# A change to a kernel

A Trainium2 kernel in Tile. Each change is traced through the code before it is run; then its result is given, and at the end why.

## The inputs

From the reference program:

~~~python
kernel_name = 'mk_seq_preln_d1_jaxref_r4_b75da5'
~~~

The reference program's inputs, by name, type and shape:

~~~text
L0_attn_x: float32 [4, 2048, 256]
L0_attn_Wq: float32 [256, 256]
L0_attn_bq: float32 [256]
L0_attn_Wk: float32 [256, 256]
L0_attn_bk: float32 [256]
L0_attn_Wv: float32 [256, 256]
L0_attn_bv: float32 [256]
L0_attn_Wo: float32 [256, 256]
L0_attn_bo: float32 [256]
L0_attn_prior_lambda: float32 []
L0_ffn_wqkv: float32 [2, 256, 1536]
L0_ffn_q_scale: float32 [2, 64]
L0_ffn_k_scale: float32 [2, 64]
L0_ffn_wo: float32 [2, 512, 256]
L0_ffn_ln_g: float32 [2, 256]
L0_ffn_ln_b: float32 [2, 256]
L0_ffn_w1: float32 [2, 256, 1364]
L0_ffn_b1: float32 [2, 1364]
L0_ffn_w2: float32 [2, 682, 256]
L0_ffn_b2: float32 [2, 256]
~~~

## The kernel

This version passes the check below. Parts that the changes do not touch are left out, as marked.

~~~python
from contextlib import ExitStack
from functools import partial
import numpy as np
import concourse.bass as bass
import concourse.tile as tile
from concourse import mybir
from concourse._compat import with_exitstack
F32 = mybir.dt.float32
F32R = mybir.dt.float32r
BF16 = mybir.dt.bfloat16
AF = mybir.ActivationFunctionType
ALU = mybir.AluOpType
AX = mybir.AxisListType
PSUM = bass.MemoryType.PSUM
DRAM = bass.MemoryType.DRAM
P = 128
D = 256
B, N = 4, 2048
NC = N // P
QT = 512
NQT = N // QT
# ... lines 22 to 37 stand in the diff
HID = 682
FULL = HID // P
TAIL = HID - FULL * P
TB = 64
NB = 2 * FULL + 1
EPS = 1e-5
SLOTS, FETCH_AT = 32, -70
AT = {
    "spread": (-20, -11, -8),
    "product": (-1, 5, 22),
# ... lines 48 to 52 left out
    "parts": (51, 52, 44, 44),
# ... lines 54 to 83 left out
    for at in (0, 2 * P):
# ... lines 85 to 95 left out
def rotary_tables():
    half = np.arange(0, LD, 2, dtype=np.float32)
# ... lines 98 to 104 left out
    out = np.stack([cos * scale, sin * scale, cos / scale, sin / scale], 1).astype(np.float32)
    return np.ascontiguousarray(out.reshape(NC, P, 4, LD // 2).transpose(1, 0, 2, 3))
class Timetable:
    def __init__(self):
        self.runs = {}
        self.slot = 0
    def put(self, slot, piece):
        self.runs.setdefault(slot, []).append(piece)
    def add(self, gen, start, stride=1):
# ... lines 114 to 117 left out
    def run(self, until=None):
        while self.runs and (until is None or self.slot < until):
            for piece in self.runs.pop(self.slot, []):
# ... lines 121 to 144 left out
    out: bass.AP,
):
    nc = tc.nc
    batches = x.shape[0]
    cp = ctx.enter_context(tc.tile_pool(name="const", bufs=1))
    small = ctx.enter_context(tc.tile_pool(name="small", bufs=4))
    dp = ctx.enter_context(tc.tile_pool(name="dram", bufs=1, space=DRAM))
    cst = cp.tile([P, C_BAND], F32, tag="cst", name="cst")
    nc.sync.dma_start(cst, consts[:, :C_BAND])
    mask = cst[:, C_MASK : C_MASK + 3 * P]
# ... lines 155 to 165 stand in the diff
        w["wo"] = [P, 2, 4 * D]
        w["w1"] = [P, 2, 2 * NB * P]
        w["w2"] = [P, 2, (FULL + 1) * D]
        lw.append({key: dp.tile(v, F32, tag=f"{key}{l}", name=f"{key}{l}") for key, v in w.items()})
        b1s.append(cp.tile([P, NB], F32, tag=f"b1{l}", name=f"b1{l}"))
        b2s.append(cp.tile([P, D], F32, tag=f"b2{l}", name=f"b2{l}"))
        tables.append(dp.tile([P, NC, 4, LD], F32, tag=f"td{l}", name=f"td{l}"))
    def prepare_layers(wp, psum):
        def load(dst, src):
            tc.keep_in_program_order(nc.sync.dma_start(dst, src))
        def staged(width, name):
# ... lines 177 to 184 stand in the diff
            )
            yield
            load(dst[:, 0, at : at + width], h.bitcast(F32))
            load(dst[:, 1, at : at + width], low.bitcast(F32))
        for l in range(DEPTH):
            w = lw[l]
            b1 = b1s[l]
            nc.gpsimd.memset(b1, 0.0)
            load(b2s[l], l_b2[l].partition_broadcast(P))
            lb = wp.tile([P, 2, 2], F32, tag="lb", name=f"lb{l}")
            sc = wp.tile([P, 2, LD], F32, tag="sc", name=f"sc{l}")
            load(sc[:, 0], l_qs[l].partition_broadcast(P))
            load(sc[:, 1], l_ks[l].partition_broadcast(P))
            with nc.allow_non_contiguous_dma(reason="bias by partition"):
                load(lb[:, 0], l_g[l].rearrange("(k p) -> p k", p=P))
                load(lb[:, 1], l_b[l].rearrange("(k p) -> p k", p=P))
                for i in range(2):
                    src = l_b1[l, i * HID : (i + 1) * HID]
                    load(
                        b1[:, i * FULL : (i + 1) * FULL],
                        src[: FULL * P].rearrange("(k p) -> p k", p=P),
                    )
                    at = 0 if i else TB
                    load(
                        b1[at : at + TAIL, NB - 1 :], src[FULL * P :].rearrange("(p k) -> p k", k=1)
                    )
            yield
            for i, key in enumerate("qkv"):
                for k in range(2):
# ... lines 214 to 218 left out
                    yield
                    yield from store(s, w[key], k * INNER, name)
                    yield
            for i in range(2):
# ... lines 223 to 227 left out
                yield
                yield from store(s, w["wo"], 2 * i * D, f"wo{l}{i}")
                yield
            half = LD // 2
            for c in range(0, NC, 2):
                rot = staged(8 * LD, f"rot{l}{c}")[:, : 8 * half].rearrange(
# ... lines 234 to 237 left out
                for i in (0, 2):
                    for h in range(2):
                        cols = slice(h * half, (h + 1) * half)
# ... lines 241 to 252 left out
            for k in range(2):
                rows = l_w1[l, k * P : (k + 1) * P, :]
                for at, n in ((0, 3), (3, 2), (FULL, 3), (FULL + 3, 2), (2 * FULL, 1)):
                    name = f"w1{l}{k}{at}"
                    s = staged(n * P, name)
                    if n > 1:
                        i, first = divmod(at, FULL)
                        first = i * HID + first * P
# ... lines 261 to 277 left out
            for i in range(0, FULL + 1, 2):
# ... lines 279 to 289 left out
                yield
                yield from store(s, w["w2"], i * D, name)
                yield
    def inverse_root(dst, var, least, op):
        nc.vector.tensor_scalar(var, var, least, None, op)
        nc.gpsimd.tensor_tensor(dst, var, nhalf[:, : var.shape[1]], ALU.pow)
    def norm_stats(parts, name, pinned=False):
        n = len(parts)
        mv = small.tile([P, n, 2], F32, tag=f"mv{n}", name=f"mv_{name}")
        for i, pieces in enumerate(parts):
            st = small.tile([P, len(pieces), 6], F32, tag=f"st{len(pieces)}", name=f"st_{name}_{i}")
            for j, piece in enumerate(pieces):
                stats = nc.vector.bn_stats(st[:, j, :], piece)
                if pinned:
                    tc.keep_in_program_order(stats)
            nc.vector.bn_aggr(mv[:, i, :], st)
        var = small.tile([P, n], F32, tag=f"var{n}", name=f"var_{name}")
        nc.vector.tensor_copy(var, mv[:, :, 1])
        rstd = small.tile([P, n], F32, tag=f"rstd{n}", name=f"rstd_{name}")
        inverse_root(rstd, var, EPS, ALU.add)
        return mv, rstd
    def evacuate(h, l, ps):
        nc.scalar.copy(h, ps)
        nc.vector.tensor_tensor(l, ps, h.bitcast(F32), ALU.subtract)
    def dense(ps, lefts, rights, last=True, first=True):
        n = len(lefts)
        for k in range(n):
            (lh, ll), (rh, rl) = lefts[k], rights[k]
            for i, (a, c) in enumerate(((lh, rh), (lh, rl), (ll, rh))):
                nc.tensor.matmul(
                    ps, a, c, start=first and k == 0 and i == 0,
                    stop=last and k == n - 1 and i == 2,
                )
    def rows(t):
        return t.rearrange("c p d -> (c p) d")
    def group(t, g):
        return rows(t)[4 * g * P : (4 * g + 4) * P, :].rearrange("(c p) d -> p c d", p=P)
    def kept(key):
        return [
            dp.tile([NC, P, D], F32, tag=f"{key}{b}", name=f"{key}{b}") for b in range(batches)
        ]
    x1s, fs = kept("x1"), [kept(f"f{l}") for l in range(DEPTH)]
    def attention():
        with ExitStack() as es:
# ... lines 334 to 341 stand in the diff
            xp = es.enter_context(tc.tile_pool(name="ax", bufs=2))
            p1 = es.enter_context(tc.tile_pool(name="p1", bufs=P1, space=PSUM))
            p2 = es.enter_context(tc.tile_pool(name="p2", bufs=7 - P1, space=PSUM))
            pacc = es.enter_context(tc.tile_pool(name="pa", bufs=1, space=PSUM))
            def psum(name):
                return p2.tile([P, 512], F32, tag="ps", name=name)
            def load_x(b, g, queue=nc.gpsimd):
                t = xp.tile([P, 4, D], F32, tag="x", name=f"x{b}_{g}")
                queue.dma_start(t, group(x[b].rearrange("(c p) d -> c p d", p=P), g))
                return t
            x_first = hp.tile([P, NC, D], F32, tag="oall", name="x_first")
            def load_first(g):
                nc.sync.dma_start(
                    x_first[:, 4 * g : 4 * g + 4], group(x[0].rearrange("(c p) d -> c p d", p=P), g)
                )
            load_first(0)
            bqk_sb = hp.tile([P, 2, 2], F32, tag="bqk", name="bqk_sb")
            nc.sync.dma_start(bqk_sb, bqk)
            load_first(1)
            w = hp.tile([P, 2, 4, 2, D], F32R, tag="w", name="aw")
            def load_w(i):
                s = op.tile([P, 2, D], F32, tag="o", name=f"ws{i}")
                nc.sync.dma_start(s, wqkvo[i].rearrange("(k p) f -> p k f", p=P))
                scale = 1.0 if i else 0.25
                nc.scalar.activation(w[:, 0, i], s, AF.Copy, scale=scale)
                nc.vector.scalar_tensor_tensor(
                    w[:, 1, i], s, scale, w[:, 0, i].bitcast(F32), ALU.mult, ALU.subtract
                )
            load_w(0)
# ... lines 371 to 400 stand in the diff
                [dp.tile([P, QT], F32, tag=f"sk{m}{g}", name=f"sk{m}{g}") for g in range(NQT)]
                for m in range(2)
            ]
# ... lines 404 to 423 stand in the diff
                ]
                for k in range(2):
                    ps = psum(f"xt_{b}_{g}_{k}")
                    for i in range(4):
# ... lines 428 to 435 stand in the diff
                xT = xts[b, g]
                feats = slice(m * P, (m + 1) * P)
                dense(
                    ps,
# ... lines 440 to 502 stand in the diff
                xT = xts[b, g]
                ps = psum(f"pv_{b}_{c}")
                for i in range(2):
                    tok = slice((2 * pair + i) * P, (2 * pair + i + 1) * P)
                    dense(
                        ps[:, i * D : (i + 1) * D],
# ... lines 509 to 514 stand in the diff
                        bv_sb.rearrange("p (h d) -> p h d", d=HD),
                        ALU.add,
                    )
                yield
            def projections(b, parts):
                for g in range(4):
                    if "first" in parts:
                        yield from normed(b, g)
                        for i in range(2):
                            yield from project_qk(b, i, 0, g)
                    if "second" in parts:
                        for i in range(2):
                            yield from project_qk(b, i, 1, g)
                    if "v" in parts:
                        for pair in range(2):
                            yield from project_v(b, g, pair)
                    if g % 2:
# ... lines 532 to 563 stand in the diff
                return lo - first, hi - first, lo - off, hi - off
            tops, negs = {}, {}
            def by_band(qc, kt):
                at = WIDE + kt * QT - qc * P
                first = WIDE - (REACH - 1)
                return wide[:, at : at + QT] if first - QT < at < first + BAND else None
            mores = {}
            def chunk(u):
                return (u + TURN) % NC
            def apart(u, half):
                return any(by_band(chunk(u), 2 * half + i) is not None for i in range(2))
            def products(u, kt, keys):
                h, qc = u // NC, chunk(u)
                if h not in tops:
                    tops[h] = small.tile([P, NC, 4], F32, tag="tops", name=f"tops_{h}")
# ... lines 579 to 590 stand in the diff
                    nc.vector.tensor_reduce(top, ps, AX.X, ALU.max)
                else:
                    nc.vector.tensor_tensor_reduce(
                        ps, ps, prior, 1.0, LOWEST, ALU.add, ALU.max, top
                    )
# ... lines 596 to 602 stand in the diff
                if apart(u, half):
# ... lines 604 to 610 stand in the diff
                )
# ... lines 612 to 640 stand in the diff
                    nc.vector.tensor_tensor(ps[:, lo:hi], ps[:, lo:hi], band[:, blo:bhi], ALU.add)
            def weights(s, j):
                e = es_[s, j] = ep.tile([P, QT], F32, tag="e", name=f"e_{s}_{j}")
                nc.scalar.activation(e, sums.pop((s, j)), AF.Exp)
            def weigh(s):
                h, kc = divmod(s, NC)
                b, own = divmod(h, NH)
                if kc == 0:
                    accs[h] = pacc.tile([P, QT], F32, tag="acc", name=f"acc_{h}")
                acc = accs[h]
                for j in range(NQT):
                    nc.tensor.matmul(
                        acc[32 * j : 32 * j + 32, :], vs[b % 2][0][:, kc, own * VS : own * VS + 32],
# ... lines 654 to 660 stand in the diff
            def normalize(h):
                b, own = divmod(h, NH)
                if own == 0:
                    o_all[b] = hp.tile([P, NC, D], F32, tag="oall", name=f"oall{b}")
                o = outs.pop(h)
                ps = psum(f"ot_{h}")
                for i in range(4):
                    nc.tensor.transpose(
                        ps[:, i * P : (i + 1) * P], o[:, i * P : (i + 1) * P], ident
                    )
                ps4 = ps.rearrange("p (i j d) -> p j i d", i=4, j=4)
                inv = small.tile([P, NC, 1], F32, tag="inv", name=f"inv_{h}")
                inv4 = inv.rearrange("p (j i) d -> p j i d", j=4)
                nc.vector.reciprocal(inv4, ps4[:, :, :, HD : HD + 1])
                cols = slice(own * HD, (own + 1) * HD)
                o4 = o_all[b][:, :, cols].rearrange("p (j i) d -> p j i d", j=4)
                for j in range(4):
                    nc.vector.tensor_tensor(
                        o4[:, j], ps4[:, j, :, :HD], inv4[:, j].to_broadcast([P, 4, HD]), ALU.mult
                    )
            def residual(b):
                last = b == batches - 1
                queue = nc.sync if last else nc.gpsimd
                x1s_ = {}
                def fetch(g):
                    t = x1s_[g] = load_x(b, g, queue)
                    tc.keep_in_program_order(
                        nc.gpsimd.tensor_tensor(
                            t, t, bo_sb.unsqueeze(1).to_broadcast([P, 4, D]), ALU.add
                        )
                    )
                fetch(0)
                for g in range(4):
                    if last and g == 0:
                        fetch(1)
                    elif not last and g:
                        fetch(g)
                    x1 = x1s_.pop(g)
                    oT = [
                        xp.tile([P, 2, QT], F32R, tag=f"xT{i}", name=f"oT{i}_{b}_{g}", bufs=XT_BUFS)
                        for i in range(2)
                    ]
                    for k in range(2):
                        ps = psum(f"oT_{b}_{g}_{k}")
                        for i in range(4):
                            nc.tensor.transpose(
                                ps[:, i * P : (i + 1) * P],
# ... lines 708 to 714 stand in the diff
                        for n in range(2):
                            tok = slice((i + n) * P, (i + n + 1) * P)
                            dense(
                                ps[:, n * D : (n + 1) * D],
# ... lines 719 to 734 stand in the diff
                            nc.scalar.activation(f[:, i], f[:, i], AF.Copy, scale=rstd[:, i : i + 1])
                        else:
                            nc.gpsimd.tensor_scalar(
                                f[:, i], x1[:, i], neg[:, i : i + 1], rstd[:, i : i + 1],
                                ALU.add, ALU.mult,
                            )
                    queue.dma_start(group(fs[0][b], g), f)
                    if last and g < 2:
                        fetch(g + 2)
            def later(instruction):
                tc.keep_in_program_order(instruction)
            for g in range(5):
# ... lines 747 to 749 left out
                    load_w(2)
                    load_w(3)
                for i in range(2 if g else 0):
                    for _ in project_qk(0, i, 0, g - 1):
                        pass
                if g == 2:
                    for v, by_head in vs:
                        later(nc.gpsimd.memset(by_head[:, :, :, HD : HD + 1], 1.0))
                        later(nc.gpsimd.memset(v[:, :, NH * VS :], 0.0))
# ... lines 759 to 765 stand in the diff
            nc.sync.dma_start(bv_sb, bv.partition_broadcast(P))
            bo_sb = hp.tile([P, D], F32, tag="bo", name="bo_sb")
            nc.sync.dma_start(bo_sb, bo.partition_broadcast(P))
            band = hp.tile([P, BAND], F32, tag="band", name="band")
            nc.sync.dma_start(band, consts[:, C_BAND:])
            nc.vector.tensor_scalar(band, band, lam_sb, None, ALU.mult)
            wide = hp.tile([P, 2 * QT + P], BF16, tag="wide", name="wide")
            first = WIDE - (REACH - 1)
# ... lines 774 to 781 stand in the diff
            fillers.add(projections(0, ("v",)), 0)
            fillers.add(projections(0, ("second",)), SECOND, 2)
            fillers.add(prepare_layers(lp, psum), 24)
            for b in range(batches):
                if b:
                    fillers.add(projections(b, ("first", "second", "v")), (b - 1) * units + PROJECT_AT, STRIDE)
                fillers.add(residual(b), (b + 1) * units + LEAD + 3)
# ... lines 789 to 796 stand in the diff
                order = early + [j for j in tiles if j not in early]
                for step in ORDER:
                    what, i = step[0], int(step[1:] or 0)
                    if what in "de" and t < total:
                        half = int(apart(t, 0)) ^ i
                        if what == "d":
                            right_max(t, half)
                        else:
                            left_max(t, half)
                    elif what == "s" and tiles: score(s, order[i])
                    elif what == "x" and tiles: weights(s, order[i])
                    elif what == "f": fillers.run(t + 1)
                    elif what == "w" and 0 <= s - 1 < total: weigh(s - 1)
                h, at = divmod(t - NC, NC)
                if 0 <= h < batches * NH and at == 0:
                    negate(h)
                if 0 <= h < batches * NH and at == PLACE_AT:
                    place_max(h)
                h, at = divmod(s - NC - 1, NC)
                if 0 <= h < batches * NH and at == 0:
                    normalize(h)
            fillers.run()
    def local_layers():
        with ExitStack() as es:
            def pool(name, bufs, **kwargs):
                return es.enter_context(
                    tc.tile_pool(name=name, bufs=bufs, reuse_waits="tile", **kwargs)
                )
            w1p, tp, fp, wp, w2p = (
# ... lines 826 to 828 left out
            def psum(name):
                banks = pq if name.startswith("qkv_") else pp
                return banks.tile([P, 512], F32, tag="ps", name=name)
            qst = [fp.tile([P, 2, 4, P], F32R, tag=f"q{i}", name=f"lq{i}") for i in range(2)]
            kst = fp.tile([P, 2, 2, 2, 4, P], F32R, tag="k", name="lk")
            own = (slice(0, LD), slice(LD, P))
            ws = {}
            def load(l, keys):
                for key in keys:
                    src = lw[l][key]
                    p = w1p if key in "qkv" else w2p
                    t = p.tile(list(src.shape), F32R, tag=f"w{key}", name=f"w{key}_{l}")
                    read = nc.sync.dma_start(t.bitcast(F32), src)
                    if key not in "qkv":
                        tc.keep_in_program_order(read)
# ... lines 844 to 852 left out
            def fetch(l, b, g):
# ... lines 854 to 858 left out
                first = 4 * g * P - 1
# ... lines 860 to 870 left out
            def low(dst, src, h):
                nc.vector.tensor_tensor(dst, src, h.bitcast(F32), ALU.subtract)
            def project(at, l, b, c):
# ... lines 874 to 876 left out
                def start():
# ... lines 878 to 883 left out
                    for k in range(2):
                        src = shs[l, b, g][:, i, :] if k else fgs[l, b, g][:, i, :P]
# ... lines 886 to 902 left out
                def scale(i):
# ... lines 904 to 910 left out
                    src = m["ps", i].rearrange("p (h d) -> p h d", h=LH)
# ... lines 912 to 944 left out
            def attend(at, l, b, c):
# ... lines 946 to 950 left out
                def turn(i):
                    flat = s["r"][:, i].rearrange("p h d -> p (h d)")
                    ps = psum(f"{'qk'[i]}t_{name}")
                    for pair in range(4):
                        cols = slice(pair * P, (pair + 1) * P)
# ... lines 956 to 974 left out
                width = 2 * P if c else P
# ... lines 976 to 1024 left out
            def gather(at, l, b, c):
# ... lines 1026 to 1028 left out
                ks = (0, 1) if c else (0,)
# ... lines 1030 to 1040 left out
                def copied(pair):
# ... lines 1042 to 1044 left out
                    copy = nc.vector.tensor_copy if pair % 2 else nc.scalar.copy
# ... lines 1046 to 1064 left out
                def high_o():
                    m["oT"] = [
                        wp.tile([P, 4, P], F32R, tag=f"oT{i}", name=f"oT{i}_{name}", bufs=1)
# ... lines 1068 to 1078 left out
                def add():
                    own = fgs[l, b, c // 4][:, c % 4, :]
# ... lines 1081 to 1083 left out
            def glu(at, l, b, g):
# ... lines 1085 to 1101 left out
                def normed(i):
                    if i == 0:
                        m["hn"] = [
                            wp.tile([P, 4, P], F32, tag="gate", name=f"hn{k}_{name}", bufs=FULL + 1)
# ... lines 1106 to 1113 left out
                def turn(k):
                    if k == 0:
                        m["ht"] = [
                            wp.tile([P, 2, QT], F32R, tag=f"gt{i}", name=f"gt{i}_{name}", bufs=1)
# ... lines 1118 to 1272 left out
def kernel(**inputs):
# ... lines 1274 to 1277 left out
    args = [
        nc.dram_tensor(f"in_{k}", v.shape, mybir.dt.from_np(v.dtype), kind="ExternalInput").ap()
        for k, v in arrays.items()
    ]
    args.append(nc.dram_tensor("out_0", (B, N, D), F32, kind="ExternalOutput").ap())
# ... lines 1283 to 1286 left out
~~~

## The check

Each version is built for the chip and then run in the instruction-level simulator with its race detector on. The run must end, and the outputs must be finite and agree with the reference within bounds. A version can fail by a data race, a semaphore race, a deadlock, NaN or inf, wrong values, a read of memory that it has not written, or a refusal by the build. The simulator fills memory that was never written with NaN and refuses most reads of bytes that still belong to an earlier tile. Tile gives a tile its slot at its first write; tiles of one tag take their slots in the order in which the code first writes them, while other ready work may be reordered; a deadlock over slots is found when the kernel is built.

## Change 1, to the kernel above

~~~diff
--- before.py
+++ after.py
@@ -22,16 +22,18 @@
 NH, HD = 16, 16
 VS = HD + 1
 VW = NH * VS + 16
-KS, KM = 6 * HD, 6 * HD + 3
-LEAD = 21
+KS, KM = 3 * HD, 3 * HD + 2
+HALF = P // 2
+LEAD = 20
 PLACE_AT = 1
-PROJECT_AT, STRIDE, XT_BUFS = 60, 3, 4
+LOAD_AT = 7
+PROJECT_AT, STRIDE, XT_BUFS = 40, 1, 4
 REACH = 60
 BAND = P + 2 * (REACH - 1)
 WIDE = QT
 SECOND, TURN = 21, 9
 PART, MORE, P1 = 2, 1, 3
-ORDER = "s0 s3 d0 d1 x3 s1 x0 e1 e0 w f x1 s2 x2".split()
+ORDER = "d0 s0 d1 s3 x3 w x0 e0 s1 e1 s2 x1 f x2".split()
 LOWEST = -3.0e38
 DEPTH, LH, LD = 2, 8, 64
 INNER = LH * LD
@@ -155,11 +157,6 @@
     ident = cst[:, C_ID : C_ID + P]
     nhalf = cp.tile([P, 16], F32, tag="nhalf", name="nhalf")
     nc.gpsimd.memset(nhalf, -0.5)
-    def bf16_parts(eng, dst, src, rest):
-        eng.tensor_copy(dst[0], src)
-        eng.tensor_tensor(rest, src, dst[0], ALU.subtract)
-        eng.tensor_copy(dst[1], rest)
-        eng.tensor_tensor(dst[2], rest, dst[1], ALU.subtract)
     lw, b1s, b2s, tables = [], [], [], []
     for l in range(DEPTH):
         w = {key: [P, 2, 2 * INNER] for key in "qkv"}
@@ -177,8 +174,8 @@
             return wp.tile([P, width], F32, tag="s", name=f"s_{name}")
         def store(s, dst, at, name):
             width = s.shape[1]
-            h = wp.tile([P, width], F32R, tag="h", name=f"h_{name}")
-            low = wp.tile([P, width], F32R, tag="l", name=f"l_{name}")
+            h = wp.tile([P, width], F32R, tag="h", name=f"h_{name}", bufs=1)
+            low = wp.tile([P, width], F32R, tag="l", name=f"l_{name}", bufs=1)
             tc.keep_in_program_order(nc.scalar.copy(h, s))
             tc.keep_in_program_order(
                 nc.gpsimd.tensor_tensor(low, s, h.bitcast(F32), ALU.subtract)
@@ -334,8 +331,7 @@
             lp = es.enter_context(tc.tile_pool(name="lw", bufs=2))
             qp = es.enter_context(tc.tile_pool(name="ap", bufs=2))
             vp = es.enter_context(tc.tile_pool(name="av", bufs=1))
-            ep = es.enter_context(tc.tile_pool(name="ae", bufs=10))
-            sp = es.enter_context(tc.tile_pool(name="as", bufs=3))
+            ep = es.enter_context(tc.tile_pool(name="ae", bufs=9))
             kp = es.enter_context(tc.tile_pool(name="ak", bufs=1))
             op = es.enter_context(tc.tile_pool(name="ao", bufs=2))
             hp = es.enter_context(tc.tile_pool(name="ah", bufs=1))
@@ -371,30 +367,31 @@
             load_w(1)
             load_first(2)
             load_first(3)
-            ident_b = hp.tile([P, P], BF16, tag="idb", name="ident_b")
-            nc.vector.tensor_copy(ident_b, ident)
             lam_sb = hp.tile([P, 1], F32, tag="lam", name="lam_sb")
             nc.sync.dma_start(lam_sb, lam.partition_broadcast(P))
             nc.vector.tensor_scalar(bqk_sb[:, 0, :], bqk_sb[:, 0, :], 0.25, None, ALU.mult)
-            vs, kst = [], []
+            vs = []
             for i in range(2):
                 v = vp.tile([P, NC, VW], F32, tag=f"v{i}", name=f"v{i}")
                 vs.append((v, v[:, :, : NH * VS].rearrange("p c (h d) -> p c h d", d=VS)))
-            kds = [
-                kp.tile([P, N // 2], BF16, tag=f"kd{i}", name=f"kd{i}") for i in range(2)
-            ]
-            for i in range(3):
-                t = kp.tile([P, N], BF16, tag=f"ks{i}", name=f"ks{i}")
-                kst.append(t)
+            kds = kp.tile([P, N // 2], F32R, tag="kd", name="kd")
+            qts, kts = [], []
+            for i in range(2):
+                kt = kp.tile([P, N], F32R, tag=f"ks{i}", name=f"ks{i}")
+                for at in (HALF // 2, HALF + HALF // 2):
+                    nc.gpsimd.memset(kt[at : at + HALF // 2].bitcast(F32), 1.0)
+                kts.append(kt)
+                qt = kp.tile([P, N], F32R, tag=f"qs{i}", name=f"qs{i}")
+                qts.append(qt)
             scratch = [
                 [
-                    [dp.tile([3, P, N], BF16, tag=f"sc{i}{m}{b}", name=f"sc{i}{m}_{b}") for m in range(2)]
+                    [dp.tile([2, P, N], F32, tag=f"sc{i}{m}{b}", name=f"sc{i}{m}_{b}") for m in range(2)]
                     for i in range(2)
                 ]
                 for b in range(batches)
             ]
             scratch_d = [
-                [dp.tile([3, P, N // 2], BF16, tag=f"sd{m}{b}", name=f"sd{m}_{b}") for m in range(2)]
+                [dp.tile([2, P, N // 2], F32, tag=f"sd{m}{b}", name=f"sd{m}_{b}") for m in range(2)]
                 for b in range(batches)
             ]
             scratch_k = [
@@ -404,20 +401,30 @@
             xts, keys = {}, {}
             def normed(b, g):
                 xt = load_x(b, g) if b else x_first[:, 4 * g : 4 * g + 4]
-                pinned = b == 1 and g < 2
-                for _ in range(3 if pinned else 1):
+                if b:
+                    for _ in range(4):
+                        yield
+                mv = small.tile([P, 4, 2], F32, tag="mv4", name=f"mv_a{b}_{g}")
+                for i in range(4):
+                    st = small.tile([P, 1, 6], F32, tag="st1", name=f"st_a{b}_{g}_{i}")
+                    nc.vector.bn_stats(st[:, 0, :], xt[:, i])
+                    nc.vector.bn_aggr(mv[:, i, :], st)
                     yield
-                mv, rstd = norm_stats([[xt[:, i]] for i in range(4)], f"a{b}_{g}", pinned)
+                var = small.tile([P, 4], F32, tag="var4", name=f"var_a{b}_{g}")
+                rstd = small.tile([P, 4], F32, tag="rstd4", name=f"rstd_a{b}_{g}")
+                nc.vector.tensor_scalar(var, mv[:, :, 1], EPS, None, ALU.add)
+                nc.gpsimd.tensor_tensor(rstd, var, nhalf[:, :4], ALU.pow)
                 neg = small.tile([P, 4], F32, tag="nmean", name=f"nmean_{b}_{g}")
                 nc.vector.tensor_scalar(neg, mv[:, :, 0], -1.0, None, ALU.mult)
                 eng = nc.gpsimd if b else nc.vector
                 for i in range(4):
-                    scaled = eng.tensor_scalar(
+                    eng.tensor_scalar(
                         xt[:, i], xt[:, i], neg[:, i : i + 1], rstd[:, i : i + 1], ALU.add, ALU.mult
                     )
-                    if pinned:
-                        tc.keep_in_program_order(scaled)
                 yield
+                if b:
+                    yield
+                    yield
                 t = xts[b, g] = [
                     xp.tile([P, 2, QT], F32R, tag=f"xT{i}", name=f"xT{i}_{b}_{g}", bufs=XT_BUFS)
                     for i in range(2)
@@ -428,8 +435,10 @@
                         nc.tensor.transpose(
                             ps[:, i * P : (i + 1) * P], xt[:, i, k * P : (k + 1) * P], ident
                         )
-                    evacuate(t[0][:, k], t[1][:, k], ps)
                     yield
+                    nc.scalar.copy(t[0][:, k], ps)
+                    yield
+                    nc.vector.tensor_tensor(t[1][:, k], ps, t[0][:, k].bitcast(F32), ALU.subtract)
             def project_qk(b, i, m, g):
                 name = f"{b}_{i}_{m}_{g}"
                 ps = psum(f"pqk_{name}")
@@ -440,63 +449,61 @@
                     [[w[:, a, i, k, feats] for a in range(2)] for k in range(2)],
                     [[xT[a][:, k] for a in range(2)] for k in range(2)],
                 )
+                yield
                 bias = bqk_sb[:, i, m : m + 1]
                 if b or m:
-                    part = qp.tile([P, 3, QT], BF16, tag="part", name=f"part_{name}", bufs=PART)
-                    rest = qp.tile([P, QT], F32, tag="rest", name=f"rest_{name}")
-                    stored = [(slice(0, 3), part)]
-                    part = [part[:, a] for a in range(3)]
+                    part = qp.tile([P, 2, QT], F32R, tag="part", name=f"part_{name}", bufs=PART)
+                    part = [part[:, a] for a in range(2)]
                 else:
-                    stored = [
-                        (at, ep.tile([P, 2, QT], BF16, tag="e", name=f"part{n}_{name}")[:, : at.stop - at.start])
-                        for n, at in enumerate((slice(0, 2), slice(2, 3)))
+                    part = [
+                        ep.tile([P, QT], F32R, tag="e", name=f"part{n}_{name}") for n in range(2)
                     ]
-                    part = [stored[0][1][:, 0], stored[0][1][:, 1], stored[1][1][:, 0]]
-                    rest = ep.tile([P, QT], F32, tag="e", name=f"rest_{name}")
                     if i:
                         keys[g] = op.tile([P, QT], F32, tag="o", name=f"keys{g}")
                         nc.scalar.activation(keys[g], ps, AF.Identity, bias=bias)
                 nc.scalar.activation(part[0], ps, AF.Identity, bias=bias)
-                nc.vector.scalar_tensor_tensor(rest, ps, bias, part[0], ALU.add, ALU.subtract)
-                nc.scalar.copy(part[1], rest)
-                nc.gpsimd.tensor_tensor(part[2], rest, part[1], ALU.subtract)
                 yield
-                for at, src in stored:
+                nc.vector.scalar_tensor_tensor(
+                    part[1], ps, bias, part[0].bitcast(F32), ALU.add, ALU.subtract
+                )
+                for a in range(2):
                     nc.sync.dma_start(
-                        scratch[b][i][m][at, :, g * QT : (g + 1) * QT].rearrange("a p t -> p a t"), src
-                    )
+                        scratch[b][i][m][a, :, g * QT : (g + 1) * QT], part[a].bitcast(F32)
+                    )
+                yield
                 if i and (b or m):
+                    rest = qp.tile([P, QT], F32, tag="rest", name=f"rest_{name}", bufs=1)
                     tc.keep_in_program_order(
-                        nc.gpsimd.tensor_tensor(rest, rest, part[0], ALU.add)
-                    )
-                    yield
+                        nc.gpsimd.tensor_tensor(
+                            rest, part[0].bitcast(F32), part[1].bitcast(F32), ALU.add
+                        )
+                    )
                     nc.sync.dma_start(scratch_k[m][g], rest)
             def differences(b, m, i):
                 name = f"{b}_{m}_{i}"
                 dst = scratch_d[b][m][:, :, i * QT : (i + 1) * QT].rearrange("a p t -> p a t")
                 if b or m:
                     left = qp.tile([P, QT], F32, tag="kb", name=f"kl_{name}", bufs=1)
-                    right = qp.tile([P, QT], F32, tag="rest", name=f"kr_{name}")
+                    right = qp.tile([P, QT], F32, tag="rest", name=f"kr_{name}", bufs=1)
                     nc.sync.dma_start(left, scratch_k[m][2 * i])
                     nc.sync.dma_start(right, scratch_k[m][2 * i + 1])
                     yield
-                    part = qp.tile([P, 3, QT], BF16, tag="part", name=f"partd_{name}", bufs=PART)
+                    part = qp.tile([P, 2, QT], F32R, tag="part", name=f"partd_{name}", bufs=PART)
                     nc.gpsimd.tensor_tensor(right, right, left, ALU.subtract)
-                    bf16_parts(nc.gpsimd, [part[:, a] for a in range(3)], right, left)
+                    nc.gpsimd.tensor_copy(part[:, 0], right)
+                    nc.gpsimd.tensor_tensor(part[:, 1], right, part[:, 0].bitcast(F32), ALU.subtract)
                     yield
-                    nc.gpsimd.dma_start(dst, part)
+                    nc.gpsimd.dma_start(dst, part.bitcast(F32))
                 else:
                     left, right = keys.pop(2 * i), keys.pop(2 * i + 1)
                     parts = [
-                        ep.tile([P, 2, QT], BF16, tag="e", name=f"partd{n}_{name}") for n in range(2)
+                        ep.tile([P, QT], F32R, tag="e", name=f"partd{n}_{name}") for n in range(2)
                     ]
                     nc.vector.tensor_tensor(right, right, left, ALU.subtract)
-                    nc.scalar.copy(parts[0][:, 0], right)
-                    nc.vector.tensor_tensor(left, right, parts[0][:, 0], ALU.subtract)
-                    nc.scalar.copy(parts[0][:, 1], left)
-                    nc.gpsimd.tensor_tensor(parts[1][:, 0], left, parts[0][:, 1], ALU.subtract)
-                    nc.sync.dma_start(dst[:, :2], parts[0])
-                    nc.sync.dma_start(dst[:, 2:], parts[1][:, :1])
+                    nc.scalar.copy(parts[0], right)
+                    nc.vector.tensor_tensor(parts[1], right, parts[0].bitcast(F32), ALU.subtract)
+                    for a in range(2):
+                        nc.sync.dma_start(dst[:, a], parts[a].bitcast(F32))
                     yield
             def project_v(b, g, pair):
                 c = 4 * g + 2 * pair
@@ -509,6 +516,8 @@
                         [[xT[a][:, k, tok] for a in range(2)] for k in range(2)],
                         [[w[:, a, 2, k, :] for a in range(2)] for k in range(2)],
                     )
+                yield
+                for i in range(2):
                     nc.vector.tensor_tensor(
                         vs[b % 2][1][:, c + i, :, :HD],
                         ps[:, i * D : (i + 1) * D].rearrange("p (h d) -> p h d", d=HD),
@@ -532,32 +541,32 @@
                         for m in range(2):
                             if ("first", "second")[m] in parts:
                                 yield from differences(b, m, g // 2)
-            qst = {}
+            def place(h):
+                return HALF * (h % 2), h // 2 % 2
+            def load_rows(h, dst, src, cols, first):
+                own = h % NH
+                r = slice((own % 8) * HD, (own % 8 + 1) * HD)
+                at = place(h)[0]
+                dst = dst.bitcast(F32)
+                if first:
+                    nc.sync.dma_start(
+                        dst[at : at + 2 * HD, cols], src[:1, r, cols].to_broadcast([2, HD, cols.stop - cols.start])
+                    )
+                    nc.sync.dma_start(dst[at + 2 * HD : at + KS, cols], src[1, r, cols])
+                else:
+                    nc.sync.dma_start(dst[at : at + 2 * HD, cols], src[:, r, cols])
+                    nc.sync.dma_start(dst[at + 2 * HD : at + KS, cols], src[0, r, cols])
             def load_head(h):
                 b, own = divmod(h, NH)
-                m, r = own // 8, slice((own % 8) * HD, (own % 8 + 1) * HD)
-                q = qst[h] = sp.tile([P, N], BF16, tag="qs", name=f"qs_{h}")
-                k = kst[h % 3]
-                at = 0
-                for n in (3, 2, 1):
-                    to = slice(at, at + n * HD)
-                    nc.sync.dma_start(
-                        q[to, :],
-                        scratch[b][0][m][3 - n : 4 - n, r, :].to_broadcast([n, HD, N]),
-                    )
-                    nc.sync.dma_start(
-                        k[to, :], scratch[b][1][m][:n, r, :]
-                    )
-                    at += n * HD
+                i = place(h)[1]
+                load_rows(h, qts[i], scratch[b][0][own // 8], slice(0, N), True)
+                load_rows(h, kts[i], scratch[b][1][own // 8], slice(0, N), False)
             def load_differences(h, cols):
                 b, own = divmod(h, NH)
-                m, r = own // 8, slice((own % 8) * HD, (own % 8 + 1) * HD)
-                at = 0
-                for n in (3, 2, 1):
-                    nc.sync.dma_start(
-                        kds[h % 2][at : at + n * HD, cols], scratch_d[b][m][:n, r, cols]
-                    )
-                    at += n * HD
+                load_rows(h, kds, scratch_d[b][own // 8], cols, False)
+            def stack(h, tiles, rows=KS):
+                at, i = place(h)
+                return tiles[i][at : at + rows]
             def in_band(first, at):
                 off = at * P - (REACH - 1)
                 lo, hi = max(first, off), min(first + QT, off + BAND)
@@ -579,12 +588,12 @@
                     nc.gpsimd.memset(tops[h], LOWEST)
                 ps = p1.tile([P, QT], F32, tag="s1", name=f"s1_{u}_{kt}")
                 nc.tensor.matmul(
-                    ps, qst[h][:KS, qc * P : (qc + 1) * P], keys, start=True, stop=True
+                    ps, stack(h, qts)[:, qc * P : (qc + 1) * P], keys, start=True, stop=True
                 )
                 return ps
             def tile_max(u, kt):
                 h, qc = u // NC, chunk(u)
-                ps = products(u, kt, kst[h % 3][:KS, kt * QT : (kt + 1) * QT])
+                ps = products(u, kt, stack(h, kts)[:, kt * QT : (kt + 1) * QT])
                 top = tops[h][:, qc, kt : kt + 1]
                 prior = by_band(qc, kt)
                 if prior is None:
@@ -596,7 +605,8 @@
             def right_max(u, half):
                 if apart(u, half):
                     return tile_max(u, 2 * half + 1)
-                ps = products(u, 2 * half + 1, kds[u // NC % 2][:KS, half * QT : (half + 1) * QT])
+                at = place(u // NC)[0]
+                ps = products(u, 2 * half + 1, kds[at : at + KS, half * QT : (half + 1) * QT])
                 more = mores[u, half] = ep.tile([P, QT], F32, tag="more", name=f"more_{u}", bufs=MORE)
                 nc.scalar.activation(more, ps, AF.Relu)
             def left_max(u, half):
@@ -604,7 +614,7 @@
                     return tile_max(u, 2 * half)
                 h, qc = u // NC, chunk(u)
                 kt = 2 * half
-                ps = products(u, kt, kst[h % 3][:KS, kt * QT : (kt + 1) * QT])
+                ps = products(u, kt, stack(h, kts)[:, kt * QT : (kt + 1) * QT])
                 more = mores.pop((u, half))
                 nc.vector.tensor_tensor_reduce(
                     more, ps, more, 1.0, LOWEST, ALU.add, ALU.max, tops[h][:, qc, kt : kt + 1]
@@ -612,29 +622,30 @@
             def negate(h):
                 neg = small.tile([P, NC], F32, tag="neg", name=f"neg_{h}")
                 nc.vector.tensor_reduce(neg, tops.pop(h), AX.X, ALU.max, negate=True)
-                part = negs[h] = small.tile([P, 3, NC], BF16, tag="negp", name=f"negp_{h}")
-                rest = small.tile([P, NC], F32, tag="negr", name=f"negr_{h}")
-                bf16_parts(nc.vector, [part[:, i] for i in range(3)], neg, rest)
+                part = negs[h] = small.tile([P, 2, NC], F32R, tag="negp", name=f"negp_{h}")
+                nc.vector.tensor_copy(part[:, 0], neg)
+                nc.vector.tensor_tensor(part[:, 1], neg, part[:, 0].bitcast(F32), ALU.subtract)
             def place_max(h):
                 part = negs.pop(h)
-                pt = p2.tile([P, 2 * QT], BF16, tag="ps", name=f"mt_{h}")
-                nc.tensor.transpose(pt[: 3 * NC, :P], part.rearrange("p a c -> p (a c)"), ident_b)
-                row = small.tile([3 * NC, P], BF16, tag="row", name=f"row_{h}")
-                nc.scalar.copy(row, pt[: 3 * NC, :P])
-                nc.sync.dma_start(
-                    qst[h][KS:KM, :], row
+                pt = psum(f"mt_{h}")
+                nc.tensor.transpose(
+                    pt[: 2 * NC, :P], part.rearrange("p a c -> p (a c)").bitcast(F32), ident
                 )
+                row = small.tile([2 * NC, P], F32R, tag="row", name=f"row_{h}", bufs=1)
+                nc.scalar.copy(row, pt[: 2 * NC, :P])
+                at, i = place(h)
+                nc.sync.dma_start(qts[i][at + KS : at + KM, :].bitcast(F32), row.bitcast(F32))
             es_, sums, accs, outs = {}, {}, {}, {}
             def by_dve(s, j):
                 lo, hi = in_band(j * QT, s % NC)[:2]
                 return lo < hi
             def score(s, j):
                 h, kc = divmod(s, NC)
-                q, k = qst[h], kst[h % 3]
+                q, k = stack(h, qts, KM), stack(h, kts, KM)
                 ps = sums[s, j] = psum(f"s2_{s}_{j}")
                 lo, hi, blo, bhi = in_band(j * QT, kc)
                 nc.tensor.matmul(
-                    ps, k[:KM, kc * P : (kc + 1) * P], q[:KM, j * QT : (j + 1) * QT],
+                    ps, k[:, kc * P : (kc + 1) * P], q[:, j * QT : (j + 1) * QT],
                     start=True, stop=True,
                 )
                 if by_dve(s, j):
@@ -654,7 +665,6 @@
                         es_.pop((s, j)), start=kc == 0, stop=kc == NC - 1,
                     )
                 if kc == NC - 1:
-                    del qst[h]
                     o = outs[h] = op.tile([P, QT], F32, tag="o", name=f"o_{h}")
                     nc.scalar.copy(o, accs.pop(h))
             o_all = {}
@@ -708,7 +718,12 @@
                                 o_all[b][:, 4 * g + i, k * P : (k + 1) * P],
                                 ident,
                             )
-                        evacuate(oT[0][:, k], oT[1][:, k], ps)
+                        yield
+                        nc.scalar.copy(oT[0][:, k], ps)
+                        yield
+                        nc.vector.tensor_tensor(
+                            oT[1][:, k], ps, oT[0][:, k].bitcast(F32), ALU.subtract
+                        )
                     yield
                     for i in (0, 2):
                         ps = psum(f"ao_{b}_{g}_{i}")
@@ -719,16 +734,27 @@
                                 [[oT[a][:, k, tok] for a in range(2)] for k in range(2)],
                                 [[w[:, a, 3, k, :] for a in range(2)] for k in range(2)],
                             )
+                        yield
                         nc.vector.tensor_tensor(
                             x1[:, i : i + 2], x1[:, i : i + 2],
                             ps.rearrange("p (c f) -> p c f", c=2), ALU.add,
                         )
+                    queue.dma_start(group(x1s[b], g), x1)
+                    mv = small.tile([P, 4, 2], F32, tag="mv4", name=f"mv_f{b}_{g}")
+                    for i in range(4):
                         yield
-                    queue.dma_start(group(x1s[b], g), x1)
-                    mv, rstd = norm_stats([[x1[:, i]] for i in range(4)], f"f{b}_{g}")
+                        st = small.tile([P, 1, 6], F32, tag="st1", name=f"st_f{b}_{g}_{i}")
+                        nc.vector.bn_stats(st[:, 0, :], x1[:, i])
+                        nc.vector.bn_aggr(mv[:, i, :], st)
+                    var = small.tile([P, 4], F32, tag="var4", name=f"var_f{b}_{g}")
+                    rstd = small.tile([P, 4], F32, tag="rstd4", name=f"rstd_f{b}_{g}")
+                    nc.vector.tensor_scalar(var, mv[:, :, 1], EPS, None, ALU.add)
+                    nc.gpsimd.tensor_tensor(rstd, var, nhalf[:, :4], ALU.pow)
                     neg = small.tile([P, 4], F32, tag="nmean", name=f"nmeanf_{b}_{g}")
                     nc.vector.tensor_scalar(neg, mv[:, :, 0], -1.0, None, ALU.mult)
                     f = xp.tile([P, 4, D], F32, tag="f", name=f"f_{b}_{g}", bufs=1)
+                    if not last:
+                        yield
                     for i in range(4):
                         if last:
                             nc.scalar.activation(f[:, i], x1[:, i], AF.Identity, bias=neg[:, i : i + 1])
@@ -759,7 +785,8 @@
                 if g in (2, 4):
                     for _ in differences(0, 0, g // 2 - 1):
                         pass
-            load_head(0)
+            for h in range(2):
+                load_head(h)
             for i in range(2):
                 load_differences(0, slice(i * QT, (i + 1) * QT))
             bv_sb = hp.tile([P, D], F32, tag="bv", name="bv_sb")
@@ -774,8 +801,6 @@
             later(nc.gpsimd.memset(wide[:, :first], 0.0))
             later(nc.gpsimd.memset(wide[:, first + BAND :], 0.0))
             nc.vector.tensor_copy(wide[:, first : first + BAND], band)
-            for t in kst:
-                later(nc.gpsimd.memset(t[KS:KM, :], 1.0))
             units = NH * NC
             total = batches * units
             fillers = Timetable()
@@ -789,8 +814,9 @@
             es.enter_context(tc.manual_schedule(engines={mybir.EngineType.PE, mybir.EngineType.Activation, mybir.EngineType.DVE}))
             for t in range(total + LEAD + 3):
                 s = t - LEAD
-                if t < total and t % NC == 11 and t // NC + 1 < batches * NH:
-                    load_head(t // NC + 1)
+                if t < total and t % NC == LOAD_AT and t // NC + 1 < batches * NH:
+                    if t // NC:
+                        load_head(t // NC + 1)
                     load_differences(t // NC + 1, slice(0, N // 2))
                 tiles = range(NQT) if 0 <= s < total else ()
                 early = [j for j in tiles if by_dve(s, j)]
~~~

### Trace

1. The diff, in order.
 - Constants: `KS, KM` become 48, 50; `HALF` 64; `LEAD` 21→20; `LOAD_AT` 7; `PROJECT_AT, STRIDE` 60, 3→40, 1; a new `ORDER`.
 - `bf16_parts` removed; `store` tiles `h`, `l` get bufs=1.
 - `ep` 10→9 buffers; pool `sp` removed.
 - `ident_b` and `kst` removed; `kds` is one F32R tile; `qts`, `kts` are two F32R tiles each; the DRAM scratch becomes F32 with two parts.
 - `project_qk`, `differences`: two parts; `normed`, `project_qk`, `project_v`: more yields.
 - `place`, `load_rows`, `stack`, `load_head`, `load_differences`: heads sit at partition 0 or 64.
 - `products`, `right_max`, `left_max`, `score`: new operands.
 - `negate`, `place_max`: two F32R parts, an fp32 transpose.
 - `residual`: yields between transpose, copy and subtract, after each `dense` and around each statistic.
 - Loop: two heads loaded up front, later ones at `t % NC == 7`; the ones memset of `kst` removed.

2. Row contents. With `first` True, rows 0–31 hold `src[:1]` twice (qh, qh) and rows 32–47 hold ql. With it False, rows 0–31 hold kh, kl and rows 32–47 hold kh. The product is qh·kh + qh·kl + ql·kh, a proper two-part product. `kds` takes the same layout as k.

3. Ones rows. `kt[at : at + HALF // 2]` for at = 32, 96 sets rows 32–63 and 96–127 before any load. `load_rows` overwrites 32–47 and 96–111, so rows 48, 49 and 112, 113 stay 1.0. `score` reads 50 rows: k has ones there, q has the two rows from `place_max`. Both are written before being read.

4. `place_max`. `part` is [128, 2, 16]; its transpose fills `pt[:32, :128]`. The DMA puts 32×128 = 4096 elements into 2×2048 with row a·16+c going to partition a, columns c·128 onward. The copy reads F32R values already rounded in `negate`. It runs at t = 16h+17, and the first score of head h is at t = 16h+20, so the order is right. Products read only rows up to 47, clear of this write.

5. Head slots. `place` gives four slots. Head h+1 is loaded at t = 16h+7 into the slot of head h−3, whose last score is at t = 16(h−3)+15+20 = 16h−13. `kds` has two: differences of h+1 at 16h+7 replace h−1, whose products ended at 16h−1. Heads 0 and 1 are loaded up front, and head 1's differences at t=7. Closed.

6. Matmul legality. K = 48 or 50 from partition 0 or 64 lies within a 64-row half. Could two row tiles write one bank together? The Trainium skill (PSUM page) warns of that collision. Each `s1` or `ps` tile is its own bank and is read by ScalarE or VectorE before reuse, so head h at row 0 and head h+1 at row 64 never hold the same bank live.

7. Filler timing. The bodies of `add` and `run` are partly left out; the signature `add(self, gen, start, stride=1)` and `fillers.run(t + 1)` show one piece per stride, a piece ending at a yield. Cross-check on the older batch projections: about 62 pieces × 3 from 60 end near 246, just before head 16's load at 251, which agrees with that reading.
 - New batch projections, per g: `normed` 4+4+1+2+4 = 15, `project_qk` 3×4 = 12, `project_v` 2×2 = 4, so 31. Times 4 plus 8 for differences = 132; from 40 this ends near 172, before head 16's load at 247.
 - Second half of batch 0: 24+4 = 28 pieces × 2 from 21 end at 77, before head 8's load at 119.

8. `xT` tags, 4 buffers. `xts[0, 0..3]` are all live at loop start. `xts[1, 0]` is first written at piece 11, slot 51; `xts[0, 0]` had its last reader by about slot 31. `xts[1, 1]` comes at slot 82, after batch 0 is finished. Closed.

9. Residual pieces, non-last batch. Per g: the k loop yields 2×2 = 4, then `yield` 1, one after each `dense` pair = 2, four before the statistics, one under `if not last` = 12. The older code had 1+2 = 3. Transposes of g run in pieces 12g and 12g+2. `residual(b)` is added at `(b + 1) * units + LEAD + 3`; for b=0 this is 256+20+3 = 279. So reads of `o_all[0]` fall at slots:
 - g=0: 279, 281
 - g=1: 291, 293
 - g=2: 303, 305
 - g=3: 315, 317

10. Tag `x`, 2 buffers. Residual tiles start at 279, 291, 303, 315, each used up before the next fetch; `projections(2)` holds one from 296 to 309 and another from 327. At most two are live. Closed.

11. Who reuses `o_all[0]`'s memory? `normalize` has `o_all[b] = hp.tile([P, NC, D], F32, tag="oall", ...)` when `own == 0`, and `hp` is `tc.tile_pool(name="ah", bufs=1)`. One slot exists for this tag. `normalize(h)` runs when `divmod(s - NC - 1, NC)` gives at = 0: s = 16h+17, t = 16h+37. For h=16, t = 293. Its DVE write into `o4[:, j]` is the first write to `o_all[1]`, and needs the slot.

12. Is `o_all[0]` released by then? At t=293, `f` has run slots up to 293, that is pieces 0–14: g=0 and g=1. The transposes of g=2 and g=3, slots 303 to 317, are later in program order and read `o_all[0][:, 4 * g + i, ...]`. The slot therefore cannot be released before them. In the older version residual started at 280, its last transposes came at piece 9, slot 289, and `normalize(16)` was at 16·16+17+21 = 294; the reads were all ahead.

13. Could the engines step around it? `tc.manual_schedule(engines={PE, Activation, DVE})` fixes the written order on those three. DVE stops at the multiply into `o_all[1]`. PE must reach slot 303 first, passing the products of t = 294 onward. Those use three `p1` banks, freed by `tile_max` or `left_max` on DVE; units without bands also end in the DVE reduce of `left_max`. PE needs two `s1` tiles per t and runs out after one or two trips. The k=1 subtract of `oT[1]` and the bn work on DVE for g=1 are likewise behind the blocked multiply. So DVE waits for PE's transposes and PE waits for DVE: a cycle.

14. Does a slot from elsewhere help? `x_first` uses the same tag and is finished before the loop; no `bufs` override stands on either `oall` tile. The question closes against the change.

15. Space. `sp`, old `ks` and old `kd` took 12+12+4 = 28 KiB; the new q, k and `kd` take 16+16+4 = 36 KiB. Part tiles add 2 KiB, while `ep` and `rest` give back 2 KiB each, and `h`, `l` more. Growth is small and the total cannot be formed from printed lines.

16. Weighing. Layout, ones rows, maxima, row tiles and load times close. The slot cycle on `oall` at t=293 is met on every schedule, because the three engines' order is fixed, and it is found as the kernel is built. It rests on one filler piece per slot, supported by step 7. A space refusal is only possible. The forecast is a deadlock over the single `oall` slot.

Verdict before the run: it deadlocks (chance of passing: 7 in 100).

### Result

The version deadlocked.

~~~text
DeadlockException: Deadlock detected!
Tile tops_22_14693 (needed by I-14694, InstMemset from kernel.py::588) is waiting for a slot of tag 'tops' of pool 'small' (bufs=4); all of that tag's slots are held by tops_18_11920, tops_19_12620, tops_20_13347, tops_21_14051.
Tile x0_2_12608 (needed by I-12609, InstDMACopy from kernel.py::346) is waiting for a slot of tag 'x' of pool 'ax' (bufs=2); all of that tag's slots are held by x0_1_12088, x2_0_12300.
Tile oall1_12178 (needed by I-12186, InstTensorTensor from kernel.py::688) is waiting for a slot of tag 'oall' of pool 'ah' (bufs=1); all of that tag's slots are held by oall0_1624.
Tile s2_274_2_12218 (needed by I-12219, InstMatmult from kernel.py::647) is waiting for a slot of tag 'ps' of pool 'p2' (bufs=4); all of that tag's slots are held by oT_0_1_1_12171, ot_16_12179, s2_274_0_12194, s2_274_1_12213.
If the tiles on a line above must be live at the same time, raise bufs= for their tag or give some of them another tag.
  line 1309, in kernel: with tile.TileContext(nc) as tc:
~~~

## Trying a fix

Steps 11 to 13 found it: `oall1`, needed by the multiply of `normalize(16)` at t=293, waits for the one slot held by `oall0`, while the `g` 2 and 3 transposes come at slots 303 to 317. `oT_0_1_1`, created just before `oall1`, is piece 14.

~~~diff
--- before.py
+++ after.py
@@ -692,5 +692,5 @@
                 last = b == batches - 1
                 queue = nc.sync if last else nc.gpsimd
-                x1s_ = {}
+                x1s_, turned = {}, {}
                 def fetch(g):
                     t = x1s_[g] = load_x(b, g, queue)
@@ -702,10 +702,5 @@
                 fetch(0)
                 for g in range(4):
-                    if last and g == 0:
-                        fetch(1)
-                    elif not last and g:
-                        fetch(g)
-                    x1 = x1s_.pop(g)
-                    oT = [
+                    oT = turned[g] = [
                         xp.tile([P, 2, QT], F32R, tag=f"xT{i}", name=f"oT{i}_{b}_{g}", bufs=XT_BUFS)
                         for i in range(2)
@@ -725,4 +720,11 @@
                             oT[1][:, k], ps, oT[0][:, k].bitcast(F32), ALU.subtract
                         )
+                for g in range(4):
+                    if last and g == 0:
+                        fetch(1)
+                    elif not last and g:
+                        fetch(g)
+                    x1 = x1s_.pop(g)
+                    oT = turned.pop(g)
                     yield
                     for i in (0, 2):
~~~

All eight transpose groups come first, two pieces each, so the last is piece 14 at slot 293, in the filler run ahead of `normalize(16)`. The yields stay. Four `oT` pairs fill the four `xT` buffers, but the first is read by slot 297, before `xts[2, 0]` is written at 308. Tag `x` holds at most two. The margin is zero slots, and other faults of this large change may have been hidden. Chance of passing: 77 in 100.

The patched version passed the check.

The run bears out the ordering argument: with each transpose of `o_all[b]` written ahead of the next batch's `normalize`, the build no longer deadlocks and the check passes; the patched version was not run on a chip. It cures the fault and keeps every yield. Given up is the mixing of a later group's transposes with an earlier group's `dense`. A second `oall` buffer was another place, at 16 KiB per partition; whether it fits was not tried.

## Why change 1 failed

A tile's first write waits until its slot's former tile has had its last read. `manual_schedule` fixes the written order within each of PE, Activation and DVE. The first write of `oall1` is on DVE and the late reads of `oall0` are on PE, behind the matmuls of t=294. The message shows one of these waiting for a `ps` slot, with all four slots held by tiles whose remaining reads stand behind the multiply: `ot_16` is read by DVE from `normalize(16)` on, `oT_0_1_1` by a later subtract, `s2_274_0` by a later band add, and the Exp of `s2_274_1` stands on Activation behind that of `s2_274_0`. So PE cannot reach the transposes. The rule comes from the code's fixed order and the message. Three pieces per group protected the first kernel: its last transposes stood at slot 289, before `normalize(16)` at 294.

On a chip. The build stops while the instructions are being ordered, so no program exists and nothing reaches a chip.

The trace in hindsight. The forecast before the first run was right, by the real cause. Steps 11 and 12 decided it.

Step 13 is false in "PE needs two `s1` tiles per t and runs out": d0, d1, e0 and e1 make four, and the message shows PE out of `ps` slots in `p2`. It is also false that the `p1` banks are freed only on DVE: `right_max` without a band is read by the Relu on Activation.

Step 7 is off in "about 62 pieces": the older batch-1 projections have 60 yields, so 61 pieces, the last in slot 240. Its one-piece-per-slot reading rested on left-out lines; the results support it, since the patched version passes with its last transposes at slot 293, no slot to spare. Step 8 is one slot early: in `normed` the `xT` tile of batch 1 is first written by the `nc.scalar.copy` in piece 12, slot 52, and piece 11 only transposes into `ps`; its conclusion stands. Step 15's total stayed open; no run was refused for space.

To carry over. When yields are added to a generator that uses a pooled tile, recount the slot of its last use against the slot where the tile that takes over its buffer is first written, above all where a manual schedule fixes the engines' order. If the last use is written later, check whether anything ahead of it on its own engine waits for work behind that write.
